# A change to a kernel

A Trainium2 kernel in raw Bass. Each change is traced through the code before it is run; then its result is given, and at the end why.

## The inputs

The reference program's inputs, by name, type and shape:

~~~text
dense_ctx: float32 [512, 16]
ids: int32 [512, 39]
tbl_0: float32 [125000, 16]
tbl_1: float32 [1000, 16]
tbl_2: float32 [1250, 16]
tbl_3: float32 [12500, 16]
tbl_4: float32 [1250, 16]
tbl_5: float32 [1000, 16]
tbl_6: float32 [125000, 16]
tbl_7: float32 [1250, 16]
tbl_8: float32 [1000, 16]
tbl_9: float32 [1000, 16]
tbl_10: float32 [1000, 16]
tbl_11: float32 [12500, 16]
tbl_12: float32 [125000, 16]
tbl_13: float32 [12500, 16]
tbl_14: float32 [1250, 16]
tbl_15: float32 [125000, 16]
tbl_16: float32 [12500, 16]
tbl_17: float32 [1250, 16]
tbl_18: float32 [1250, 16]
tbl_19: float32 [125000, 16]
tbl_20: float32 [1250, 16]
tbl_21: float32 [1250, 16]
tbl_22: float32 [12500, 16]
tbl_23: float32 [1000, 16]
tbl_24: float32 [12500, 16]
tbl_25: float32 [125000, 16]
tbl_26: float32 [1250, 16]
tbl_27: float32 [125000, 16]
tbl_28: float32 [12500, 16]
tbl_29: float32 [125000, 16]
tbl_30: float32 [125000, 16]
tbl_31: float32 [1250, 16]
tbl_32: float32 [1000, 16]
tbl_33: float32 [125000, 16]
tbl_34: float32 [1000, 16]
tbl_35: float32 [125000, 16]
tbl_36: float32 [12500, 16]
tbl_37: float32 [1250, 16]
tbl_38: float32 [12500, 16]
W_top1: float32 [272, 512]
b_top1: float32 [512]
W_top2: float32 [512, 256]
b_top2: float32 [256]
W_top3: float32 [256, 1]
L0_rec_W0: float32 [1521, 128]
L0_rec_W1: float32 [4992, 128]
~~~

## The kernel

This version passes the check below. Parts that the changes do not touch are left out, as marked.

~~~python
from contextlib import ExitStack
import concourse.bass as bass
import concourse.mybir as mybir
import numpy as np
F = 39
D = 16
B = 512
O = 128
P = 128
TILES = B // P
PARTS = 3
R = PARTS * F
PAIRS = F * (F + 1) // 2
PT = -(-PAIRS // P)
REST = PAIRS - (PT - 1) * P
REST_AT = (0, F, 2 * F)
REST_LO = 64
REST_ROWS = 96
ROWS = [P] * (PT - 1) + [REST_ROWS]
assert REST <= F and REST_AT[1] >= 32 and REST_AT[1] + REST <= REST_LO <= REST_AT[2] and REST_AT[2] + REST <= REST_ROWS
CH = 512
CB = CH // D
CPT = P // CB
CHUNKS = TILES * CPT
SUBS = CH // P
SB = P // D
GW = F + 1
STEPS = CHUNKS * PT
SPT = CPT * PT
LAG = 5
B_RING = 2
DIRECT = [[], [], [], []]
WHOLE = 2
Z_LAG = 2
Z_RING = Z_LAG + 2
LEAD = 1
RING = LAG + 2
CUTS = [[16, 32], [14, 27], [14, 27], [14, 27]]
W1_PIECES = 3
W0_AT = 2
COPY_XI = PT - 1 + LAG
TURN_XI = COPY_XI + 2
REST_XI = TURN_XI + 1
G_AT = [TURN_XI + 4 + 2 * r for r in range(CH // P)]
TURN_A = 1
REST_XT = TURN_A + 1
FILL_A = 4
LAST = STEPS - PT + G_AT[-1] + 1
SPLIT_AT = [9, 16, 23]
SPLIT_STEP = [1, 1, 2]
X_AT = [25, 26]
A_AT = 27
S2_AT = SPT - PT + G_AT[-1] + 1
S2_STEPS = [SPT - 2] * (TILES - 2) + [12]
MLP_AT = S2_AT + SPT * (TILES - 2) + 16
HID1, HID2, DC = 512, 256, 16
H1T, H2T = HID1 // P, HID2 // P
CTX_CHUNK = 6
CTX_AT = 9 * PT
CTX_ROWS = 96
XJ = 2
def direct(s):
    return s % PT in DIRECT[s // (CPT * PT)]
SPLITS = [sum(not direct(q) for q in range(s)) for s in range(STEPS)]
DIRECT_STEPS = [s for s in range(STEPS) if direct(s)]
def chunk_at(s, offset):
    i, rest = divmod(s - offset, PT)
    return i if rest == 0 and 0 <= i < CHUNKS else None
def build(nc, ids, tables, order, dense_t, w0_pair, w0_mirror, w1,
          wt1, bt1, wt2, bt2, wt3, select, ident16, ident32, out):
    f32, bf16, f32r, i32 = mybir.dt.float32, mybir.dt.bfloat16, mybir.dt.float32r, mybir.dt.int32
    ACT, ALU = mybir.ActivationFunctionType, mybir.AluOpType
    groups = [list(zip([0] + cuts, cuts + [F])) for cuts in CUTS]
    split_no = {}
    for bt in range(TILES):
        for k in range(len(groups[bt])):
            split_no[bt, k] = len(split_no)
    ctx = ExitStack()
    with ctx:
        def sb(name, shape, dt=f32):
            return ctx.enter_context(nc.sbuf_tensor(name, shape, dt))
        def bank(name):
            return ctx.enter_context(nc.psum_tensor(name, [P, 512], f32))
        def sem(name):
            return ctx.enter_context(nc.semaphore(name))
        ids_sb = sb("ids_sb", [P, TILES, F], i32)
        emb = sb("emb", [P, TILES, F * D])
        ctx_whole = emb[0:CTX_ROWS, 0:2, :].rearrange("p t c -> p (t c)")[:, 0:2 * B].rearrange("p (j c) -> p j c", j=2)
        parts = sb("parts", [P, PARTS, F * D], bf16)
        xs = sb("xs", [R, 2, P, D], bf16)
        xa = sb("xa", [P, 2, P, D])
        sel = sb("sel", [R, PT + 1, P], bf16)
        id16 = sb("id16", [P, P], bf16)
        id32 = sb("id32", [P, P])
# ... lines 95 to 97 left out
        w0p = sb("w0p", [P, PT, O])
        w0m = sb("w0m", [P, PT, O])
# ... lines 100 to 106 left out
        diag = sb("diag", [P, 2, 2, SUBS, SB, GW], f32r)
        g = sb("g", [O, 2, GW, P])
        w1_sb = sb("w1_sb", [O, F, O])
        z1 = sb("z1", [O, B])
# ... lines 111 to 113 left out
        wt1_sb = sb("wt1_sb", [P, 2, HID1])
        wt1c_sb = sb("wt1c_sb", [CTX_ROWS, HID1], f32r)
        wt2_sb = sb("wt2_sb", [P, H1T, HID2])
        wt3_sb = sb("wt3_sb", [P, H2T])
        bt1_sb = sb("bt1_sb", [P, H1T])
        bt2_sb = sb("bt2_sb", [P, H2T])
        hidden = g[:, 0, :, :].rearrange("p m b -> p (m b)")
        h1 = hidden[:, 0:H1T * B].rearrange("p (k b) -> p k b", b=B)
        h2 = hidden[:, H1T * B:(H1T + H2T) * B].rearrange("p (k b) -> p k b", b=B)
        y_sb = sb("y_sb", [1, B])
        b_bank = [bank(f"b_bank{j}") for j in range(B_RING)]
        l1_bank = [bank(f"l1_bank{j}") for j in range(2)]
        turn_bank = bank("turn_bank")
        xi_bank = bank("xi_bank")
        g_bank = bank("g_bank")
        s2_bank = bank("s2_bank")
        turn_banks = [turn_bank, xi_bank, g_bank]
        ids_in = sem("ids_in")
        consts_in = sem("consts_in")
        w0_in = sem("w0_in")
        w1_in = sem("w1_in")
        mlp_in = sem("mlp_in")
        gathered = {key: sem(f"gathered{key[0]}_{key[1]}") for key in split_no}
        ctx_zeroed = sem("ctx_zeroed")
        ctx_in = sem("ctx_in")
        ctx_rounded = sem("ctx_rounded")
        ctx_split = sem("ctx_split")
        zero_src = sem("zero_src")
        hi_cast = sem("hi_cast")
        rest1 = sem("rest1")
        mid_cast = sem("mid_cast")
        lo_cast = sem("lo_cast")
        turn_filled = [sem(f"turn_filled{k}") for k in range(3)]
        turn_taken = [sem(f"turn_taken{k}") for k in range(3)]
        chunk0_taken = sem("chunk0_taken")
        xt_hi_done = sem("xt_hi_done")
        w0_summed = sem("w0_summed")
        w0_rounded = sem("w0_rounded")
        w0_split = sem("w0_split")
        zeroed = sem("zeroed")
        ones_set = sem("ones_set")
        selected = sem("selected")
        product = sem("product")
# ... lines 157 to 185 left out
        fill = {job: (k, n) for k, jobs in enumerate(fills) for n, job in enumerate(jobs)}
        def after(sems, *job):
            k, n = fill[job]
            return sems[k], n + 1
        GATE = [0, 3 * P, B]
        MLP_MM = H1T + H2T + 1
        mlp_bank = [*b_bank, l1_bank[0], s2_bank, *b_bank]
        @block.gpsimd
        def _(pool):
            pool.wait_ge(ids_in, 16)
            for bt in range(TILES):
                for k, (lo, hi) in enumerate(groups[bt]):
                    for n in range(lo, hi):
                        nc.gpsimd.indirect_dma_start(
                            emb[:, bt, n * D:(n + 1) * D], None, tables[order[n]],
                            bass.IndirectOffsetOnAxis(ids_sb[:, bt, order[n]:order[n] + 1], 0)
                        ).then_inc(gathered[bt, k], 16)
        @block.sync
        def _(sp):
            sp.dma_start(ids_sb[:], ids).then_inc(ids_in, 16)
            sp.dma_start(sel[:], select).then_inc(consts_in, 16)
            sp.dma_start(id16[:], ident16).then_inc(consts_in, 16)
            sp.dma_start(id32[:], ident32).then_inc(consts_in, 16)
            sp.dma_start(w0p[:], w0_pair.rearrange("t p o -> p t o")).then_inc(w0_in, 16)
            sp.dma_start(w0m[:], w0_mirror.rearrange("t p o -> p t o")).then_inc(w0_in, 16)
            sp.wait_ge(zero_src, 1)
            sp.dma_start(diag[:].rearrange("p i h s b m -> p (i h s) (b m)").bitcast(f32),
                         z1[:, 0:SB * GW].unsqueeze(1).broadcast_to([P, 4 * SUBS, SB * GW])).then_inc(zeroed, 16)
            sp.dma_start(wt1_sb[:], wt1[0:2 * P, :].rearrange("(k p) h -> p k h", p=P)).then_inc(mlp_in, 16)
            sp.dma_start(wt2_sb[:], wt2.rearrange("(k p) h -> p k h", p=P)).then_inc(mlp_in, 16)
            sp.dma_start(wt3_sb[:], wt3).then_inc(mlp_in, 16)
            sp.dma_start(bt1_sb[:], bt1).then_inc(mlp_in, 16)
            sp.dma_start(bt2_sb[:], bt2).then_inc(mlp_in, 16)
            sp.wait_ge(zeroed, 16)
            sp.wait_ge(ones_set, 2)
            for i in range(CHUNKS):
                sp.wait_ge(*after(turn_taken, "xt", i, 0))
                if i >= 2:
                    sp.wait_ge(g_summed, SUBS * (i - 1))
                for b in range(SB):
                    sp.dma_start(diag[b * D:(b + 1) * D, i % 2, :, :, b, :].bitcast(f32),
                                 xt[b * D:(b + 1) * D, i % 2, :, :, :].bitcast(f32)).then_inc(diag_in[i % 2], 16)
                if i == CTX_CHUNK:
                    sp.wait_ge(ctx_zeroed, 1)
                    for lo in range(0, CTX_ROWS, 32):
                        sp.dma_start(ctx_whole[lo:lo + DC, 0, :], dense_t).then_inc(ctx_in, 16)
                        sp.dma_start(ctx_whole[lo:lo + DC, 1, :], wt1[2 * P:2 * P + DC, :]).then_inc(ctx_in, 16)
                if i < W1_PIECES:
                    m = slice(i * F // W1_PIECES, (i + 1) * F // W1_PIECES)
                    sp.dma_start(w1_sb[:, m, :], w1.rearrange("(m n) o -> n m o", n=O)[:, m, :]).then_inc(w1_in, 16)
            sp.wait_ge(y_copied, 2)
            sp.dma_start(out.rearrange("b o -> o b"), y_sb[:]).then_inc(y_out, 16)
            sp.wait_ge(y_out, 16)
        @block.scalar
        def _(act):
            def cast_hi(bt, k):
                lo, hi = (n * D for n in groups[bt][k])
                act.wait_ge(gathered[bt, k], hi - lo)
                if bt:
                    act.wait_ge(*after(turn_filled, "x", bt - 1, XJ - 1))
                nc.scalar.activation(parts[:, 0, lo:hi], emb[:, bt, lo:hi], ACT.Copy).then_inc(hi_cast, 1)
            def cast_mid(bt, k):
                lo, hi = (n * D for n in groups[bt][k])
                act.wait_ge(rest1, split_no[bt, k] + 1)
                nc.scalar.activation(parts[:, 1, lo:hi], emb[:, bt, lo:hi], ACT.Copy).then_inc(mid_cast, 1)
            def take_x(bt, k, first=0, signal=None):
                end = CB if signal else P
                act.wait_ge(*after(turn_filled, "x", bt, k))
                nc.scalar.activation(
                    xs[:, bt % 2, first:end, k * D // XJ:(k + 1) * D // XJ],
                    turn_banks[k][0:R, :].bitcast(bf16).rearrange("p (d b) -> p b d", b=P)[:, first:end, :],
                    ACT.Copy).then_inc(signal or turn_taken[k], 1)
            def take_a(i):
                bt, c = divmod(i, CPT)
                act.wait_ge(*after(turn_filled, "a", i, 0))
                k = fill["a", i, 0][0]
                nc.scalar.activation(xa[:, bt % 2, c * CB:(c + 1) * CB, :],
                                     turn_banks[k][:].rearrange("p (b d) -> p b d", d=D),
                                     ACT.Copy).then_inc(turn_taken[k], 1)
            def take_xt(i):
                act.wait_ge(*after(turn_filled, "xt", i, 0))
                if i >= 2:
                    act.wait_ge(diag_in[i % 2], 16 * SB * (i // 2))
                nc.scalar.activation(xt[:, i % 2, 0, :, 0:F],
                                     turn_bank[:, 0:SUBS * GW].rearrange("p (s m) -> p s m", m=GW)[:, :, 0:F],
                                     ACT.Copy).then_inc(xt_hi_done, 1)
            for k in range(len(groups[0])):
                cast_hi(0, k)
                cast_mid(0, k)
            act.wait_ge(w0_summed, 1)
            nc.scalar.activation(w0_hi[:], w0p[:], ACT.Copy).then_inc(w0_rounded, 1)
            take_x(0, 0, signal=chunk0_taken)
            take_a(0)
            take_x(0, 0, first=CB)
            def round_z(s):
                rows = ROWS[s % PT]
                if direct(s):
                    return
                at = SPLITS[s] % Z_RING
                act.wait_ge(product, s + 1)
                if s >= RING:
                    act.wait_ge(l1_used, s - RING + 1)
                nc.scalar.activation(z_hi[0:rows, s % RING, :], z[0:rows, at, :], ACT.Copy).then_inc(rounded, 1)
            def take_g(j):
                bt, block = divmod(j, CPT * SUBS)
                act.wait_ge(g_summed, j + 1)
                if bt >= 2 and block == 0:
                    act.wait_ge(s2_done, bt - 1)
                    act.wait_ge(z_copied, 2 * (bt - 1))
                nc.scalar.activation(g[:, bt % 2, :, block * SB:(block + 1) * SB],
                                     g_bank[:, 0:SB * GW].rearrange("p (b m) -> p m b", m=GW),
                                     ACT.Copy).then_inc(g_copied, 1)
            def take_xi(i):
                act.wait_ge(l1_used, PT * (i + 1))
                if i:
                    act.wait_ge(*after(turn_filled, "xi", i - 1, 0))
                nc.scalar.activation(xi[:], l1_bank[i % 2][:], ACT.Copy).then_inc(xi_copied, 1)
            def round_xit(i):
                act.wait_ge(*after(turn_filled, "xi", i, 0))
                if i >= 2:
                    act.wait_ge(g_summed, SUBS * (i - 1))
                nc.scalar.activation(xit_hi[:, i % 2, :], xi_bank[:], ACT.Copy).then_inc(xit_hi_done, 1)
            def relu(m, k):
                lo, hi = GATE[m:m + 2]
                if m == 0 and k == 0:
                    act.wait_ge(mlp_in, 16 * 5)
                    act.wait_ge(s2_done, TILES - 1)
                act.wait_ge(mlp_mm, MLP_MM * m + k + 1)
                h, bias, j = (h1, bt1_sb, k) if k < H1T else (h2, bt2_sb, k - H1T)
                nc.scalar.activation(h[:, j, lo:hi], mlp_bank[k][:, 0:hi - lo], ACT.Relu,
                                     bias=bias[:, j:j + 1]).then_inc(mlp_act, 1)
            for s in range(LAST):
# ... lines 318 to 333 left out
                if (i := chunk_at(s, FILL_A)) is not None and (i + 1) % CPT:
                    take_a(i + 1)
                if bt + 1 < TILES:
                    for k, at in enumerate(SPLIT_AT):
                        if v == at:
                            cast_hi(bt + 1, k)
                        if v == at + SPLIT_STEP[1]:
                            cast_mid(bt + 1, k)
                    for k, at in enumerate(X_AT):
                        if v == at:
                            take_x(bt + 1, k)
# ... lines 345 to 350 left out
        @block.vector
        def _(dve):
            def rest_hi(bt, k):
                lo, hi = (n * D for n in groups[bt][k])
                dve.wait_ge(hi_cast, split_no[bt, k] + 1)
                nc.vector.tensor_sub(emb[:, bt, lo:hi], emb[:, bt, lo:hi], parts[:, 0, lo:hi]).then_inc(rest1, 1)
            def rest_mid(bt, k):
                lo, hi = (n * D for n in groups[bt][k])
                dve.wait_ge(mid_cast, split_no[bt, k] + 1)
                if bt:
                    dve.wait_ge(*after(turn_filled, "x", bt - 1, XJ - 1))
                nc.vector.tensor_sub(parts[:, 2, lo:hi], emb[:, bt, lo:hi], parts[:, 1, lo:hi]).then_inc(lo_cast, 1)
            nc.vector.memset(z1[:, 0:SB * GW], 0.0).then_inc(zero_src, 1)
            nc.vector.memset(xt[:, :, 0, :, F:GW].bitcast(f32), 1.0).then_inc(ones_set, 1)
            nc.vector.memset(xt[:, :, 1, :, F:GW].bitcast(f32), 0.0).then_inc(ones_set, 1)
            for k in range(len(groups[0])):
                rest_hi(0, k)
                rest_mid(0, k)
            dve.wait_ge(w0_in, 32)
            nc.vector.tensor_add(w0p[:], w0p[:], w0m[:]).then_inc(w0_summed, 1)
            def take_x(first, end, signal):
                dve.wait_ge(*after(turn_filled, "x", 0, 1))
                nc.vector.tensor_copy(
                    xs[:, 0, first:end, D // XJ:D],
                    turn_banks[1][0:R, :].bitcast(bf16).rearrange("p (d b) -> p b d", b=P)[:, first:end, :]
                ).then_inc(signal, 1)
            take_x(0, CB, chunk0_taken)
            def split_w0():
                dve.wait_ge(w0_rounded, 1)
                nc.vector.tensor_sub(w0_lo[:], w0p[:], w0_hi[:].bitcast(f32)).then_inc(w0_summed, 1)
                dve.wait_ge(w0_summed, 2)
                for lo in range(0, REST_ROWS, 32):
                    w = w0_lo if lo == 32 else w0_hi
                    nc.vector.tensor_copy(w0_rest[lo:lo + 32, :], w[lo:lo + 32, PT - 1, :]).then_inc(w0_split, 1)
            def multiply(s):
                i, t = divmod(s, PT)
                bt, c = divmod(i, CPT)
                rows = ROWS[t]
                if direct(s):
                    number = s - SPLITS[s]
                    if number == 0:
                        dve.wait_ge(zeroed, 16)
                    if number >= WHOLE:
                        dve.wait_ge(l1_used, DIRECT_STEPS[number - WHOLE] + 1)
                    target = whole[number % WHOLE][0:rows, :]
                else:
                    if SPLITS[s] >= Z_RING:
                        dve.wait_ge(remainder, SPLITS[s] - Z_RING + 1)
                        dve.wait_ge(rounded, SPLITS[s] - Z_RING + 1)
                    target = z[0:rows, SPLITS[s] % Z_RING, :]
                if t == 0:
                    dve.wait_ge(*after(turn_taken, "a", i, 0))
                dve.wait_ge(selected, s + 1)
                nc.vector.tensor_tensor(target,
                                        xa[0:rows, bt % 2, c * CB:(c + 1) * CB, :].rearrange("p b d -> p (b d)"),
# ... lines 406 to 417 left out
            def rest_xit(i):
                dve.wait_ge(xit_hi_done, i + 1)
                if i >= 2:
                    dve.wait_ge(g_summed, SUBS * (i - 1))
                nc.vector.tensor_sub(xit_lo[:, i % 2, :], xi_bank[:],
                                     xit_hi[:, i % 2, :].bitcast(f32)).then_inc(turn_taken[1], 1)
            def rest_xt(i):
                dve.wait_ge(xt_hi_done, i + 1)
                if i >= 2:
                    dve.wait_ge(diag_in[i % 2], 16 * SB * (i // 2))
                nc.vector.tensor_sub(xt[:, i % 2, 1, :, 0:F],
                                     turn_bank[:, 0:SUBS * GW].rearrange("p (s m) -> p s m", m=GW)[:, :, 0:F],
                                     xt[:, i % 2, 0, :, 0:F].bitcast(f32)).then_inc(turn_taken[0], 1)
            def copy_z(bt):
                cols = slice(bt * P, (bt + 1) * P)
                dve.wait_ge(g_copied, CPT * SUBS * (bt + 1))
                nc.vector.tensor_copy(z1[:, cols], g[:, bt % 2, F, :]).then_inc(z_copied, 1)
                dve.wait_ge(s2_done, bt + 1)
                nc.vector.tensor_copy(z2[:, cols], s2_bank[:, 0:P]).then_inc(z_copied, 1)
            for s in range(LAST):
# ... lines 438 to 444 left out
                if s == CTX_AT + 1:
                    dve.wait_ge(ctx_rounded, 2)
                    for j, (part, lo) in enumerate([(dt_sb, 32), (wt1c_sb, 64)]):
                        nc.vector.tensor_sub(part[lo:lo + 32, :], ctx_whole[lo:lo + 32, j, :],
                                             part[lo:lo + 32, :].bitcast(f32)).then_inc(ctx_split, 1)
                if s == W0_AT:
                    split_w0()
# ... lines 452 to 456 left out
                    rest_xt(i)
                if bt + 1 < TILES:
                    for k, at in enumerate(SPLIT_AT):
                        if v == at + SPLIT_STEP[0]:
                            rest_hi(bt + 1, k)
                        if v == at + SPLIT_STEP[2]:
                            rest_mid(bt + 1, k)
                tile, k = divmod(s - S2_AT, SPT)
                if 0 <= tile < TILES - 1 and k == S2_STEPS[tile]:
                    copy_z(tile)
            copy_z(TILES - 1)
            for m in range(2):
                lo, hi = GATE[m:m + 2]
                dve.wait_ge(mlp_mm, MLP_MM * (m + 1))
                nc.vector.tensor_copy(y_sb[:, lo:hi], l1_bank[1][0:1, lo:hi]).then_inc(y_copied, 1)
        @block.tensor
        def _(pe):
            def turn_free(*job):
                k, n = fill[job]
                if n:
                    pe.wait_ge(turn_taken[k], n)
            def turn_x(bt, k):
                turn_free("x", bt, k)
                if k == 0:
                    pe.wait_ge(lo_cast, split_no[bt, len(groups[bt]) - 1] + 1)
                bank16 = turn_banks[k][:, :].bitcast(bf16)
                for j in range(D // XJ):
                    last = nc.tensor.transpose(bank16[0:R, j * P:(j + 1) * P],
                                               parts[:, :, :].rearrange("p k (m d) -> p (k m) d", d=D)[:, :, k * D // XJ + j],
                                               id16[:])
                last.then_inc(turn_filled[fill["x", bt, k][0]], 1)
            def features_there(i):
                bt, c = divmod(i, CPT)
                if i == 0:
                    pe.wait_ge(chunk0_taken, XJ)
                elif c == 0 or i == 1:
                    for k in range(XJ):
                        pe.wait_ge(*after(turn_taken, "x", bt, k))
            def columns(bt, c):
                return xs[:, bt % 2, c * CB:(c + 1) * CB, :].rearrange("p b d -> p (b d)")
            def fill_a(i):
                turn_free("a", i, 0)
                features_there(i)
                k = fill["a", i, 0][0]
                nc.tensor.matmul(turn_banks[k][:], sel[:, PT, :], columns(i // CPT, i % CPT),
                                 start=True, stop=True).then_inc(turn_filled[k], 1)
# ... lines 503 to 542 left out
            def turn_xi(i):
                pe.wait_ge(xi_copied, i + 1)
                turn_free("xi", i, 0)
                for r in range(SUBS):
                    last = nc.tensor.transpose(xi_bank[:, r * P:(r + 1) * P], xi[:, r * P:(r + 1) * P], id32[:])
                last.then_inc(turn_filled[fill["xi", i, 0][0]], 1)
            def g_block(j):
                i, r = divmod(j, SUBS)
                if r == 0:
                    pe.wait_ge(*after(turn_taken, "xi", i, 0))
                    pe.wait_ge(diag_in[i % 2], 16 * SB * (i // 2 + 1))
                if j:
                    pe.wait_ge(g_copied, j)
                x_hi, x_lo = (diag[:, i % 2, h, r, :, :].rearrange("p b m -> p (b m)") for h in range(2))
                y_hi, y_lo = (w[:, i % 2, r * P:(r + 1) * P] for w in (xit_hi, xit_lo))
                o = g_bank[:, 0:SB * GW]
                nc.tensor.matmul(o, y_hi, x_hi, start=True, stop=False)
                nc.tensor.matmul(o, y_hi, x_lo, start=False, stop=False)
                nc.tensor.matmul(o, y_lo, x_hi, start=False, stop=True).then_inc(g_summed, 1)
            def layer2(bt, first, end):
                if first == end:
                    return
                if first == 0:
                    if bt == 0:
                        pe.wait_ge(w1_in, 16 * W1_PIECES)
                    pe.wait_ge(g_copied, CPT * SUBS * (bt + 1))
                    if bt:
                        pe.wait_ge(z_copied, 2 * bt)
                for m in range(first, end):
                    last = nc.tensor.matmul(s2_bank[:, 0:P], w1_sb[:, order[m], :], g[:, bt % 2, m, :],
                                            start=m == 0, stop=m == F - 1)
                if end == F:
                    last.then_inc(s2_done, 1)
            def mlp1(m, k, first=True, second=True):
                lo, hi = GATE[m:m + 2]
# ... lines 578 to 588 left out
            def mlp2(m, k):
                lo, hi = GATE[m:m + 2]
                for kk in range(H1T):
                    if k == 0:
                        pe.wait_ge(mlp_act, (H1T + H2T) * m + kk + 1)
                    last = nc.tensor.matmul(mlp_bank[H1T + k][:, 0:hi - lo], wt2_sb[:, kk, k * P:(k + 1) * P],
                                            h1[:, kk, lo:hi], start=kk == 0, stop=kk == H1T - 1)
                last.then_inc(mlp_mm, 1)
            def mlp3(m):
                lo, hi = GATE[m:m + 2]
                if m:
                    pe.wait_ge(y_copied, 1)
                for k in range(H2T):
                    pe.wait_ge(mlp_act, (H1T + H2T) * m + H1T + k + 1)
                    last = nc.tensor.matmul(l1_bank[1][0:1, lo:hi], wt3_sb[:, k:k + 1], h2[:, k, lo:hi],
                                            start=k == 0, stop=k == H2T - 1)
                last.then_inc(mlp_mm, 1)
            pe.wait_ge(consts_in, 48)
            for k in range(XJ):
                turn_x(0, k)
            fill_a(0)
# ... lines 610 to 682 left out
        for at in REST_AT:
# ... lines 684 to 686 left out
def _selections(pairs):
    s = np.zeros((R, PT + 1, P), np.float32)
    for t in range(PT + 1):
        for p in range(P):
            m = pairs[t, p, 1] if t < PT else p % F
            if m >= 0:
                s[m::F, t, p] = 1.0
    return s
def kernel(**inputs):
# ... lines 696 to 699 left out
    rows = [a[f"tbl_{f}"].shape[0] for f in range(F)]
    order = sorted(range(F), key=lambda f: rows[f])
    pairs = _pairs()
    w0 = a["L0_rec_W0"]
    w0_pair = np.zeros((PT, P, O), w0.dtype)
    w0_mirror = np.zeros((PT, P, O), w0.dtype)
    for t, p in zip(*np.nonzero(pairs[:, :, 1] >= 0)):
        n, m = (order[x] for x in pairs[t, p])
        w0_pair[t, p] = w0[n * F + m]
        if n != m:
            w0_mirror[t, p] = w0[m * F + n]
    arrays = {
        "ids": np.ascontiguousarray(a["ids"].reshape(TILES, P, F).transpose(1, 0, 2)),
        "dense_t": np.ascontiguousarray(a["dense_ctx"].T),
        "w0_pair": w0_pair,
# ... lines 715 to 718 left out
        "wt2": a["W_top2"],
        "bt2": np.ascontiguousarray(a["b_top2"].reshape(H2T, P).T),
        "wt3": np.ascontiguousarray(a["W_top3"].reshape(H2T, P).T),
        "select": _selections(pairs).astype(ml_dtypes.bfloat16),
        "ident16": np.eye(P, dtype=ml_dtypes.bfloat16),
        "ident32": np.eye(P, dtype=np.float32),
    }
    arrays.update({f"tbl_{f}": a[f"tbl_{f}"] for f in range(F)})
    nc = bacc.Bacc("TRN2", target_bir_lowering=False, num_devices=1)
    aps = {k: nc.dram_tensor(k, v.shape, mybir.dt.from_np(v.dtype), kind="ExternalInput").ap()
           for k, v in arrays.items()}
    tables = [aps.pop(f"tbl_{f}") for f in range(F)]
    out = nc.dram_tensor("y", (B, 1), mybir.dt.float32, kind="ExternalOutput").ap()
    build(nc, tables=tables, order=order, out=out, **aps)
    return run_bass_kernel_spmd(nc, [arrays], core_ids=[0]).results[0]["y"]
~~~

## The check

Each version is built for the chip and then run in the instruction-level simulator with its race detector on. The run must end, and the outputs must be finite and agree with the reference within bounds. A version can fail by a data race, a semaphore race, a deadlock, NaN or inf, wrong values, a read of memory that it has not written, or a refusal by the build. The simulator fills memory that was never written with NaN and refuses most reads of bytes that still belong to an earlier tile.

## Change 1, to the kernel above

~~~diff
--- before.py
+++ after.py
@@ -35,7 +35,16 @@
 Z_RING = Z_LAG + 2
 LEAD = 1
 RING = LAG + 2
-CUTS = [[16, 32], [14, 27], [14, 27], [14, 27]]
+LOOK_P = 125
+LOOK_MAX = 1250
+LOOKS = [19, 19, 6, 6]
+LOOK_SPLIT = 9
+IDS_GROUP = 4
+CUTS = [[19, 34], [27, 34], [24, 32], [22, 30]]
+MATCH_RING = 4
+EARLY = 4
+NEXT_AT = [0, 17, 47]
+NEXT_STEPS = [20, 32, 29]
 W1_PIECES = 3
 W0_AT = 2
 COPY_XI = PT - 1 + LAG
@@ -46,8 +55,8 @@
 REST_XT = TURN_A + 1
 FILL_A = 4
 LAST = STEPS - PT + G_AT[-1] + 1
+EMBED_AT = [3, SPT + 2]
 SPLIT_AT = [9, 16, 23]
-SPLIT_STEP = [1, 1, 2]
 X_AT = [25, 26]
 A_AT = 27
 S2_AT = SPT - PT + G_AT[-1] + 1
@@ -66,11 +75,35 @@
 def chunk_at(s, offset):
     i, rest = divmod(s - offset, PT)
     return i if rest == 0 and 0 <= i < CHUNKS else None
-def build(nc, ids, tables, order, dense_t, w0_pair, w0_mirror, w1,
+def release(bt, number):
+    if bt == 0:
+        return 0
+    if bt == 1:
+        return number - EARLY + 1
+    return NEXT_AT[bt - 1] + number * NEXT_STEPS[bt - 1] // (F - LOOKS[bt])
+def build(nc, ids, row_numbers, small_tables, tables, order, dense_t, w0_pair, w0_mirror, w1,
           wt1, bt1, wt2, bt2, wt3, select, ident16, ident32, out):
     f32, bf16, f32r, i32 = mybir.dt.float32, mybir.dt.bfloat16, mybir.dt.float32r, mybir.dt.int32
     ACT, ALU = mybir.ActivationFunctionType, mybir.AluOpType
+    rows_of = [tables[f].shape[0] for f in order]
+    small = sum(n <= LOOK_MAX for n in rows_of)
+    blocks_of = [n // LOOK_P for n in rows_of[:small]]
+    classes = []
+    for n in range(small):
+        if classes and blocks_of[n] == blocks_of[classes[-1][0]]:
+            classes[-1] = (classes[-1][0], n + 1)
+        else:
+            classes.append((n, n + 1))
+    class_blocks = [blocks_of[lo] for lo, hi in classes]
+    assert LOOKS[0] == LOOKS[1] == small and LOOKS[2] == LOOKS[3] <= classes[0][1]
+    look_banks = [(0, LOOK_SPLIT), (LOOK_SPLIT, small)]
+    ids_groups = [[(lo, min(lo + IDS_GROUP, n)) for lo in range(0, n, IDS_GROUP)] for n in LOOKS]
+    ids_before = [sum(len(g) for g in ids_groups[:bt]) for bt in range(TILES + 1)]
     groups = [list(zip([0] + cuts, cuts + [F])) for cuts in CUTS]
+    looks = [(0, *classes[0]), (0, *classes[1]), (2, 0, LOOKS[2])]
+    look_class = [0, 1, 0]
+    look_blocks = [class_blocks[k] for k in look_class]
+    first_match = [sum(look_blocks[:j]) for j in range(len(looks) + 1)]
     split_no = {}
     for bt in range(TILES):
         for k in range(len(groups[bt])):
@@ -84,9 +117,10 @@
         def sem(name):
             return ctx.enter_context(nc.semaphore(name))
         ids_sb = sb("ids_sb", [P, TILES, F], i32)
-        emb = sb("emb", [P, TILES, F * D])
-        ctx_whole = emb[0:CTX_ROWS, 0:2, :].rearrange("p t c -> p (t c)")[:, 0:2 * B].rearrange("p (j c) -> p j c", j=2)
-        parts = sb("parts", [P, PARTS, F * D], bf16)
+        feat = sb("feat", [P, 2, PARTS, F * D])
+        feat_top = feat[:, :, :, :].rearrange("p s k c -> p s (k c)").bitcast(bf16).rearrange(
+            "p s (k m d h) -> p s k m d h", k=PARTS, d=D, h=2)
+        ctx_whole = feat[0:CTX_ROWS, 1, 1:3, :].rearrange("p k c -> p (k c)")[:, 0:2 * B].rearrange("p (j c) -> p j c", j=2)
         xs = sb("xs", [R, 2, P, D], bf16)
         xa = sb("xa", [P, 2, P, D])
         sel = sb("sel", [R, PT + 1, P], bf16)
@@ -121,6 +155,32 @@
         h1 = hidden[:, 0:H1T * B].rearrange("p (k b) -> p k b", b=B)
         h2 = hidden[:, H1T * B:(H1T + H2T) * B].rearrange("p (k b) -> p k b", b=B)
         y_sb = sb("y_sb", [1, B])
+        numbers = sb("numbers", [LOOK_P, sum(class_blocks)])
+        g_mem = g[:, :, :, :].rearrange("p s m b -> p (s m b)")
+        homes = [[g_mem, 2 * GW * P], [xa[:, :, :, :].rearrange("p k b d -> p (k b d)"), 2 * P * D],
+                 [w1_sb[:, :, :].rearrange("p m o -> p (m o)"), F * O], [z[:, :, :].rearrange("p k c -> p (k c)"), Z_RING * CH],
+                 [wt1_sb[:, :, :].rearrange("p k h -> p (k h)"), 2 * HID1], [wt2_sb[:, :, :].rearrange("p k h -> p (k h)"), H1T * HID2]]
+        def lodge(size):
+            home = next(h for h in homes if h[1] >= size)
+            mem = home[0][:, 0:size]
+            home[0], home[1] = home[0][:, size:], home[1] - size
+            return mem
+        table, table_top = [], []
+        for (lo, hi), c in zip(classes, class_blocks):
+            mem = lodge(PARTS * (hi - lo) * c * D)[0:LOOK_P]
+            table.append(mem.rearrange("p (k c) -> p k c", k=PARTS))
+            table_top.append(mem.bitcast(bf16).rearrange("p (k n c d h) -> p k n c d h", k=PARTS, n=hi - lo, d=D, h=2))
+        mem = lodge(2 * TILES * F)
+        ids_f = mem.rearrange("p (h c) -> p h c", h=2)
+        ids_top = mem.bitcast(bf16).rearrange("p (h t f w) -> p h t f w", h=2, t=TILES, w=2)
+        ids16 = []
+        for t, lo, hi in looks:
+            ids16.append(lodge(2 * (hi - lo) * P // 2)[0:LOOK_P].bitcast(mybir.dt.int16).rearrange(
+                "p (t n b) -> p t n b", t=2, b=P))
+        one_hot_mem = {k: [lodge((looks[k][2] - looks[k][1]) * P) for c in range(MATCH_RING)] for k in (1, 0)}
+        one_hot_mem[2] = one_hot_mem[0]
+        one_hot = [[mem[0:LOOK_P, 0:(hi - lo) * P].bitcast(bf16).rearrange("p (t n b) -> p t n b", t=2, b=P)
+                    for mem in one_hot_mem[k]] for k, (t, lo, hi) in enumerate(looks)]
         b_bank = [bank(f"b_bank{j}") for j in range(B_RING)]
         l1_bank = [bank(f"l1_bank{j}") for j in range(2)]
         turn_bank = bank("turn_bank")
@@ -128,7 +188,20 @@
         g_bank = bank("g_bank")
         s2_bank = bank("s2_bank")
         turn_banks = [turn_bank, xi_bank, g_bank]
+        ids_banks = [*l1_bank, *turn_banks]
+        looked_banks = [b_bank, l1_bank, [g_bank], [s2_bank]]
         ids_in = sem("ids_in")
+        turner_in = sem("turner_in")
+        numbers_in = sem("numbers_in")
+        table_in = [sem(f"table_in{k}") for k in range(len(classes))]
+        table_rest = sem("table_rest")
+        ids_cast = sem("ids_cast")
+        ids_rest = sem("ids_rest")
+        ids_turned = sem("ids_turned")
+        ids_taken = sem("ids_taken")
+        matched = sem("matched")
+        looked_up = sem("looked_up")
+        embedded = sem("embedded")
         consts_in = sem("consts_in")
         w0_in = sem("w0_in")
         w1_in = sem("w1_in")
@@ -139,10 +212,8 @@
         ctx_rounded = sem("ctx_rounded")
         ctx_split = sem("ctx_split")
         zero_src = sem("zero_src")
-        hi_cast = sem("hi_cast")
         rest1 = sem("rest1")
-        mid_cast = sem("mid_cast")
-        lo_cast = sem("lo_cast")
+        rest2 = sem("rest2")
         turn_filled = [sem(f"turn_filled{k}") for k in range(3)]
         turn_taken = [sem(f"turn_taken{k}") for k in range(3)]
         chunk0_taken = sem("chunk0_taken")
@@ -195,28 +266,28 @@
             pool.wait_ge(ids_in, 16)
             for bt in range(TILES):
                 for k, (lo, hi) in enumerate(groups[bt]):
-                    for n in range(lo, hi):
+                    for n in range(max(lo, LOOKS[bt]), hi):
+                        number = n - LOOKS[bt]
+                        if bt == 1 and number == 0:
+                            pool.wait_ge(looked_up, first_match[2])
+                        if (step := release(bt, number)) > 0:
+                            pool.wait_ge(product, step)
                         nc.gpsimd.indirect_dma_start(
-                            emb[:, bt, n * D:(n + 1) * D], None, tables[order[n]],
+                            feat[:, bt % 2, 0, n * D:(n + 1) * D], None, tables[order[n]],
                             bass.IndirectOffsetOnAxis(ids_sb[:, bt, order[n]:order[n] + 1], 0)
                         ).then_inc(gathered[bt, k], 16)
         @block.sync
         def _(sp):
             sp.dma_start(ids_sb[:], ids).then_inc(ids_in, 16)
+            sp.dma_start(id16[:], ident16).then_inc(turner_in, 16)
+            sp.dma_start(numbers[:], row_numbers).then_inc(numbers_in, 16)
+            for k in range(len(classes)):
+                sp.dma_start(table[k][:, 0, :], small_tables[k]).then_inc(table_in[k], 16)
+            sp.dma_start(id32[:], ident32).then_inc(consts_in, 16)
             sp.dma_start(sel[:], select).then_inc(consts_in, 16)
-            sp.dma_start(id16[:], ident16).then_inc(consts_in, 16)
-            sp.dma_start(id32[:], ident32).then_inc(consts_in, 16)
             sp.dma_start(w0p[:], w0_pair.rearrange("t p o -> p t o")).then_inc(w0_in, 16)
             sp.dma_start(w0m[:], w0_mirror.rearrange("t p o -> p t o")).then_inc(w0_in, 16)
-            sp.wait_ge(zero_src, 1)
-            sp.dma_start(diag[:].rearrange("p i h s b m -> p (i h s) (b m)").bitcast(f32),
-                         z1[:, 0:SB * GW].unsqueeze(1).broadcast_to([P, 4 * SUBS, SB * GW])).then_inc(zeroed, 16)
-            sp.dma_start(wt1_sb[:], wt1[0:2 * P, :].rearrange("(k p) h -> p k h", p=P)).then_inc(mlp_in, 16)
-            sp.dma_start(wt2_sb[:], wt2.rearrange("(k p) h -> p k h", p=P)).then_inc(mlp_in, 16)
-            sp.dma_start(wt3_sb[:], wt3).then_inc(mlp_in, 16)
-            sp.dma_start(bt1_sb[:], bt1).then_inc(mlp_in, 16)
-            sp.dma_start(bt2_sb[:], bt2).then_inc(mlp_in, 16)
-            sp.wait_ge(zeroed, 16)
+            sp.wait_ge(zeroed, 4)
             sp.wait_ge(ones_set, 2)
             for i in range(CHUNKS):
                 sp.wait_ge(*after(turn_taken, "xt", i, 0))
@@ -231,23 +302,21 @@
                         sp.dma_start(ctx_whole[lo:lo + DC, 0, :], dense_t).then_inc(ctx_in, 16)
                         sp.dma_start(ctx_whole[lo:lo + DC, 1, :], wt1[2 * P:2 * P + DC, :]).then_inc(ctx_in, 16)
                 if i < W1_PIECES:
+                    if i == 0:
+                        sp.wait_ge(looked_up, first_match[-1])
                     m = slice(i * F // W1_PIECES, (i + 1) * F // W1_PIECES)
                     sp.dma_start(w1_sb[:, m, :], w1.rearrange("(m n) o -> n m o", n=O)[:, m, :]).then_inc(w1_in, 16)
+                if i == W1_PIECES:
+                    sp.dma_start(wt1_sb[:], wt1[0:2 * P, :].rearrange("(k p) h -> p k h", p=P)).then_inc(mlp_in, 16)
+                    sp.dma_start(wt2_sb[:], wt2.rearrange("(k p) h -> p k h", p=P)).then_inc(mlp_in, 16)
+                    sp.dma_start(wt3_sb[:], wt3).then_inc(mlp_in, 16)
+                    sp.dma_start(bt1_sb[:], bt1).then_inc(mlp_in, 16)
+                    sp.dma_start(bt2_sb[:], bt2).then_inc(mlp_in, 16)
             sp.wait_ge(y_copied, 2)
             sp.dma_start(out.rearrange("b o -> o b"), y_sb[:]).then_inc(y_out, 16)
             sp.wait_ge(y_out, 16)
         @block.scalar
         def _(act):
-            def cast_hi(bt, k):
-                lo, hi = (n * D for n in groups[bt][k])
-                act.wait_ge(gathered[bt, k], hi - lo)
-                if bt:
-                    act.wait_ge(*after(turn_filled, "x", bt - 1, XJ - 1))
-                nc.scalar.activation(parts[:, 0, lo:hi], emb[:, bt, lo:hi], ACT.Copy).then_inc(hi_cast, 1)
-            def cast_mid(bt, k):
-                lo, hi = (n * D for n in groups[bt][k])
-                act.wait_ge(rest1, split_no[bt, k] + 1)
-                nc.scalar.activation(parts[:, 1, lo:hi], emb[:, bt, lo:hi], ACT.Copy).then_inc(mid_cast, 1)
             def take_x(bt, k, first=0, signal=None):
                 end = CB if signal else P
                 act.wait_ge(*after(turn_filled, "x", bt, k))
@@ -269,9 +338,24 @@
                 nc.scalar.activation(xt[:, i % 2, 0, :, 0:F],
                                      turn_bank[:, 0:SUBS * GW].rearrange("p (s m) -> p s m", m=GW)[:, :, 0:F],
                                      ACT.Copy).then_inc(xt_hi_done, 1)
-            for k in range(len(groups[0])):
-                cast_hi(0, k)
-                cast_mid(0, k)
+            def take_ids(t):
+                for j, (lo, hi) in enumerate(ids_groups[t]):
+                    act.wait_ge(ids_turned, ids_before[t] + j + 1)
+                    k = next(k for k, look in enumerate(looks) if look[0] <= t < look[0] + 2 and look[1] <= lo < look[2])
+                    nc.scalar.activation(ids16[k][:, t - looks[k][0], lo - looks[k][1]:hi - looks[k][1], :],
+                                         ids_banks[j][0:LOOK_P, 0:(hi - lo) * P].rearrange("p (n b) -> p n b", b=P),
+                                         ACT.Copy).then_inc(ids_taken, 1)
+            act.wait_ge(ids_in, 16)
+            nc.scalar.activation(ids_f[:, 0, :], ids_sb[:, :, :].rearrange("p t f -> p (t f)"),
+                                 ACT.Copy).then_inc(ids_cast, 1)
+            for t in range(TILES):
+                take_ids(t)
+            act.wait_ge(zero_src, 1)
+            for i in range(2):
+                for h in range(2):
+                    nc.scalar.activation(diag[:, i, h, :, :, :].rearrange("p s b m -> p s (b m)"),
+                                         z1[:, 0:SB * GW].unsqueeze(1).broadcast_to([P, SUBS, SB * GW]),
+                                         ACT.Copy).then_inc(zeroed, 1)
             act.wait_ge(w0_summed, 1)
             nc.scalar.activation(w0_hi[:], w0p[:], ACT.Copy).then_inc(w0_rounded, 1)
             take_x(0, 0, signal=chunk0_taken)
@@ -334,11 +418,6 @@
                 if (i := chunk_at(s, FILL_A)) is not None and (i + 1) % CPT:
                     take_a(i + 1)
                 if bt + 1 < TILES:
-                    for k, at in enumerate(SPLIT_AT):
-                        if v == at:
-                            cast_hi(bt + 1, k)
-                        if v == at + SPLIT_STEP[1]:
-                            cast_mid(bt + 1, k)
                     for k, at in enumerate(X_AT):
                         if v == at:
                             take_x(bt + 1, k)
@@ -351,23 +430,76 @@
         @block.vector
         def _(dve):
             def rest_hi(bt, k):
-                lo, hi = (n * D for n in groups[bt][k])
-                dve.wait_ge(hi_cast, split_no[bt, k] + 1)
-                nc.vector.tensor_sub(emb[:, bt, lo:hi], emb[:, bt, lo:hi], parts[:, 0, lo:hi]).then_inc(rest1, 1)
+                lo, hi = groups[bt][k]
+                cols = slice(lo * D, hi * D)
+                if lo < LOOKS[bt]:
+                    dve.wait_ge(embedded, 2 * min(bt + 1, 2) + max(bt - 1, 0))
+                if hi > LOOKS[bt]:
+                    dve.wait_ge(gathered[bt, k], 16 * (hi - max(lo, LOOKS[bt])))
+                if bt >= 2:
+                    dve.wait_ge(*after(turn_filled, "x", bt - 2, XJ - 1))
+                top = feat_top[:, bt % 2, 0, lo:hi, :, 1].rearrange("p m d -> p (m d)")
+                nc.vector.tensor_sub(feat[:, bt % 2, 1, cols], feat[:, bt % 2, 0, cols], top).then_inc(rest1, 1)
             def rest_mid(bt, k):
-                lo, hi = (n * D for n in groups[bt][k])
-                dve.wait_ge(mid_cast, split_no[bt, k] + 1)
-                if bt:
-                    dve.wait_ge(*after(turn_filled, "x", bt - 1, XJ - 1))
-                nc.vector.tensor_sub(parts[:, 2, lo:hi], emb[:, bt, lo:hi], parts[:, 1, lo:hi]).then_inc(lo_cast, 1)
+                lo, hi = groups[bt][k]
+                cols = slice(lo * D, hi * D)
+                dve.wait_ge(rest1, split_no[bt, k] + 1)
+                top = feat_top[:, bt % 2, 1, lo:hi, :, 1].rearrange("p m d -> p (m d)")
+                nc.vector.tensor_sub(feat[:, bt % 2, 2, cols], feat[:, bt % 2, 1, cols], top).then_inc(rest2, 1)
             nc.vector.memset(z1[:, 0:SB * GW], 0.0).then_inc(zero_src, 1)
             nc.vector.memset(xt[:, :, 0, :, F:GW].bitcast(f32), 1.0).then_inc(ones_set, 1)
             nc.vector.memset(xt[:, :, 1, :, F:GW].bitcast(f32), 0.0).then_inc(ones_set, 1)
+            def match(k):
+                t, lo, hi = looks[k]
+                need = ids_before[t + 1] + next(j for j, g in enumerate(ids_groups[t + 1]) if g[1] >= hi) + 1
+                first_number = sum(class_blocks[:look_class[k]])
+                for c in range(look_blocks[k]):
+                    if c == 0:
+                        dve.wait_ge(ids_taken, need)
+                    if k == 2 and c == 0:
+                        dve.wait_ge(looked_up, first_match[1])
+                    if c >= MATCH_RING:
+                        dve.wait_ge(looked_up, first_match[k] + c - MATCH_RING + 1)
+                    nc.vector.tensor_scalar(one_hot[k][c % MATCH_RING].rearrange("p t n b -> p (t n b)"),
+                                            ids16[k].rearrange("p t n b -> p (t n b)"),
+                                            numbers[:, first_number + c:first_number + c + 1], None,
+                                            ALU.is_equal).then_inc(matched, 1)
+            def split_table(k):
+                dve.wait_ge(table_in[k], 16)
+                for part in range(PARTS - 1):
+                    if part:
+                        dve.wait_ge(table_rest, 2 * k + 1)
+                    top = table_top[k][:, part, :, :, :, 1].rearrange("p n c d -> p (n c d)")
+                    nc.vector.tensor_sub(table[k][:, part + 1, :], table[k][:, part, :], top).then_inc(table_rest, 1)
+            def embed(t):
+                if t < 2:
+                    dve.wait_ge(looked_up, first_match[2])
+                    banks = look_banks
+                else:
+                    dve.wait_ge(looked_up, first_match[3])
+                    banks = [(0, LOOKS[t])]
+                    dve.wait_ge(*after(turn_filled, "x", t - 2, XJ - 1))
+                for bank, (lo, hi) in enumerate(banks):
+                    nc.vector.reduce_sum(
+                        feat[:, t % 2, 0, lo * D:hi * D].rearrange("p (n d) -> p n d", d=D),
+                        looked_banks[t][bank][:, 0:(hi - lo) * PARTS * D].rearrange("p (n k d) -> p n d k", k=PARTS, d=D),
+                        mybir.AxisListType.X).then_inc(embedded, 1)
+            dve.wait_ge(ids_cast, 1)
+            nc.vector.tensor_sub(ids_f[:, 1, :], ids_f[:, 0, :],
+                                 ids_top[:, 0, :, :, 1].rearrange("p t f -> p (t f)")).then_inc(ids_rest, 1)
+            split_table(0)
+            dve.wait_ge(numbers_in, 16)
+            match(0)
+            split_table(1)
+            match(1)
+            dve.wait_ge(w0_in, 32)
+            nc.vector.tensor_add(w0p[:], w0p[:], w0m[:]).then_inc(w0_summed, 1)
+            match(2)
+            embed(0)
+            embed(1)
             for k in range(len(groups[0])):
                 rest_hi(0, k)
                 rest_mid(0, k)
-            dve.wait_ge(w0_in, 32)
-            nc.vector.tensor_add(w0p[:], w0p[:], w0m[:]).then_inc(w0_summed, 1)
             def take_x(first, end, signal):
                 dve.wait_ge(*after(turn_filled, "x", 0, 1))
                 nc.vector.tensor_copy(
@@ -389,7 +521,7 @@
                 if direct(s):
                     number = s - SPLITS[s]
                     if number == 0:
-                        dve.wait_ge(zeroed, 16)
+                        dve.wait_ge(zeroed, 4)
                     if number >= WHOLE:
                         dve.wait_ge(l1_used, DIRECT_STEPS[number - WHOLE] + 1)
                     target = whole[number % WHOLE][0:rows, :]
@@ -457,10 +589,13 @@
                     rest_xt(i)
                 if bt + 1 < TILES:
                     for k, at in enumerate(SPLIT_AT):
-                        if v == at + SPLIT_STEP[0]:
+                        if v == at:
                             rest_hi(bt + 1, k)
-                        if v == at + SPLIT_STEP[2]:
+                        if v == at + 1:
                             rest_mid(bt + 1, k)
+                for t, at in zip((2, 3), EMBED_AT):
+                    if s == at:
+                        embed(t)
                 tile, k = divmod(s - S2_AT, SPT)
                 if 0 <= tile < TILES - 1 and k == S2_STEPS[tile]:
                     copy_z(tile)
@@ -471,6 +606,32 @@
                 nc.vector.tensor_copy(y_sb[:, lo:hi], l1_bank[1][0:1, lo:hi]).then_inc(y_copied, 1)
         @block.tensor
         def _(pe):
+            def turn_ids(t):
+                for j, (lo, hi) in enumerate(ids_groups[t]):
+                    if t:
+                        pe.wait_ge(ids_taken, ids_before[t - 1] + j + 1)
+                    for n in range(lo, hi):
+                        for h in range(2):
+                            last = nc.tensor.matmul(ids_banks[j][0:LOOK_P, (n - lo) * P:(n - lo + 1) * P],
+                                                    ids_top[:, h, t, order[n]:order[n] + 1, 1].broadcast_to([P, LOOK_P]),
+                                                    id16[:], start=h == 0, stop=h == 1)
+                    last.then_inc(ids_turned, 1)
+            def look_up(k):
+                t0, lo, hi = looks[k]
+                for c in range(look_blocks[k]):
+                    pe.wait_ge(matched, first_match[k] + c + 1)
+                    for t in range(t0, t0 + 2):
+                        banks = look_banks if t < 2 else [(0, LOOKS[t])]
+                        for n in range(lo, hi):
+                            bank = next(j for j, b in enumerate(banks) if b[0] <= n < b[1])
+                            at = (n - banks[bank][0]) * PARTS * D
+                            last = nc.tensor.matmul(looked_banks[t][bank][:, at:at + PARTS * D],
+                                                    one_hot[k][c % MATCH_RING][:, t - t0, n - lo, :],
+                                                    table_top[look_class[k]][:, :, n - lo, c, :, 1],
+                                                    start=(t, bank) not in opened,
+                                                    stop=c == look_blocks[k] - 1 and n == banks[bank][1] - 1)
+                            opened.add((t, bank))
+                    last.then_inc(looked_up, 1)
             def turn_free(*job):
                 k, n = fill[job]
                 if n:
@@ -478,11 +639,11 @@
             def turn_x(bt, k):
                 turn_free("x", bt, k)
                 if k == 0:
-                    pe.wait_ge(lo_cast, split_no[bt, len(groups[bt]) - 1] + 1)
+                    pe.wait_ge(rest2, split_no[bt, len(groups[bt]) - 1] + 1)
                 bank16 = turn_banks[k][:, :].bitcast(bf16)
                 for j in range(D // XJ):
                     last = nc.tensor.transpose(bank16[0:R, j * P:(j + 1) * P],
-                                               parts[:, :, :].rearrange("p k (m d) -> p (k m) d", d=D)[:, :, k * D // XJ + j],
+                                               feat_top[:, bt % 2, :, :, k * D // XJ + j, 1].rearrange("p k m -> p (k m)"),
                                                id16[:])
                 last.then_inc(turn_filled[fill["x", bt, k][0]], 1)
             def features_there(i):
@@ -553,6 +714,8 @@
                     pe.wait_ge(diag_in[i % 2], 16 * SB * (i // 2 + 1))
                 if j:
                     pe.wait_ge(g_copied, j)
+                else:
+                    pe.wait_ge(embedded, 5)
                 x_hi, x_lo = (diag[:, i % 2, h, r, :, :].rearrange("p b m -> p (b m)") for h in range(2))
                 y_hi, y_lo = (w[:, i % 2, r * P:(r + 1) * P] for w in (xit_hi, xit_lo))
                 o = g_bank[:, 0:SB * GW]
@@ -565,6 +728,7 @@
                 if first == 0:
                     if bt == 0:
                         pe.wait_ge(w1_in, 16 * W1_PIECES)
+                        pe.wait_ge(embedded, 6)
                     pe.wait_ge(g_copied, CPT * SUBS * (bt + 1))
                     if bt:
                         pe.wait_ge(z_copied, 2 * bt)
@@ -603,7 +767,18 @@
                     last = nc.tensor.matmul(l1_bank[1][0:1, lo:hi], wt3_sb[:, k:k + 1], h2[:, k, lo:hi],
                                             start=k == 0, stop=k == H2T - 1)
                 last.then_inc(mlp_mm, 1)
-            pe.wait_ge(consts_in, 48)
+            opened = set()
+            pe.wait_ge(turner_in, 16)
+            pe.wait_ge(ids_rest, 1)
+            for t in range(TILES):
+                turn_ids(t)
+            pe.wait_ge(table_rest, 2)
+            pe.wait_ge(ids_taken, ids_before[TILES])
+            look_up(0)
+            pe.wait_ge(table_rest, 4)
+            look_up(1)
+            look_up(2)
+            pe.wait_ge(consts_in, 32)
             for k in range(XJ):
                 turn_x(0, k)
             fill_a(0)
@@ -708,6 +883,9 @@
         w0_pair[t, p] = w0[n * F + m]
         if n != m:
             w0_mirror[t, p] = w0[m * F + n]
+    small = [n for n in sorted(rows) if n <= LOOK_MAX]
+    assert all(n % LOOK_P == 0 for n in small)
+    blocks = sorted({n // LOOK_P for n in small})
     arrays = {
         "ids": np.ascontiguousarray(a["ids"].reshape(TILES, P, F).transpose(1, 0, 2)),
         "dense_t": np.ascontiguousarray(a["dense_ctx"].T),
@@ -719,15 +897,20 @@
         "wt2": a["W_top2"],
         "bt2": np.ascontiguousarray(a["b_top2"].reshape(H2T, P).T),
         "wt3": np.ascontiguousarray(a["W_top3"].reshape(H2T, P).T),
+        "row_numbers": np.concatenate([np.arange(LOOK_P * c, dtype=np.float32).reshape(LOOK_P, c) for c in blocks], axis=1),
         "select": _selections(pairs).astype(ml_dtypes.bfloat16),
         "ident16": np.eye(P, dtype=ml_dtypes.bfloat16),
         "ident32": np.eye(P, dtype=np.float32),
     }
+    for k, c in enumerate(blocks):
+        arrays[f"small_{k}"] = np.concatenate([a[f"tbl_{f}"].reshape(LOOK_P, c * D) for f in order
+                                               if rows[f] == LOOK_P * c], axis=1)
     arrays.update({f"tbl_{f}": a[f"tbl_{f}"] for f in range(F)})
     nc = bacc.Bacc("TRN2", target_bir_lowering=False, num_devices=1)
     aps = {k: nc.dram_tensor(k, v.shape, mybir.dt.from_np(v.dtype), kind="ExternalInput").ap()
            for k, v in arrays.items()}
     tables = [aps.pop(f"tbl_{f}") for f in range(F)]
+    small_tables = [aps.pop(f"small_{k}") for k in range(len(blocks))]
     out = nc.dram_tensor("y", (B, 1), mybir.dt.float32, kind="ExternalOutput").ap()
-    build(nc, tables=tables, order=order, out=out, **aps)
+    build(nc, tables=tables, small_tables=small_tables, order=order, out=out, **aps)
     return run_bass_kernel_spmd(nc, [arrays], core_ids=[0]).results[0]["y"]
~~~

### Trace

1. The diff, in order.
- Constants: LOOKS = [19, 19, 6, 6], LOOK_SPLIT = 9, new CUTS, MATCH_RING = 4, NEXT_AT, EMBED_AT = [3, 30]; SPLIT_STEP goes.
- `release` gates gathers by `product`. `build` gains row_numbers and small_tables, classes, looks, ids_groups.
- `emb` and `parts` become `feat` [P, 2, 3, 624] f32 with bf16 high-half view `feat_top`; `ctx_whole` moves to slot 1, planes 1 and 2.
- `lodge` places tables, ids_f, ids16 and one_hot inside g, xa, w1_sb, z, wt1_sb, wt2_sb.
- `ids_banks` = l1 banks, turn_bank, xi_bank, g_bank; `looked_banks` = b_bank, l1_bank, [g_bank], [s2_bank].
- Semaphores: hi_cast, mid_cast, lo_cast out; turner_in, table_in, ids_*, matched, looked_up, embedded, rest2 in.
- Pool: gathers only n >= LOOKS[bt]. Sync: reordered loads; the diag fill leaves; weights wait for lookups.
- Act: ids copies, diag zeroing. DVE: match, split_table, embed, new rest_hi and rest_mid.
- PE: turn_ids, look_up, two `embedded` waits, consts_in 32. Host: row_numbers, small_k.

2. Gather counts. Tile 0 groups are (0,19), (19,34), (34,39); group 0 has no gather and rest_hi waits only `embedded` 2. Tile 1 group (0,27) has 8 gathers and waits 16 * (27 - 19) = 128. Tile 2 group (0,24) has 18 and waits 288. Each matches the increments.

3. Slot reuse in `feat`. Tile 2 gathers overwrite slot 0 plane 0 from `release(2, 0)` = 17. PT = 7 and SPT = 28, so product 17 follows multiply(0), which waited for "a" 0, which followed the tile 0 transposes through chunk0_taken. Tile 3 starts at 47, past step 28, where tile 1's transposes were needed. The gathers close. embed(2) and embed(3) wait `turn_filled` for "x" of t - 2.

4. `ctx_whole` and tile 3: rest_hi(3, 0) writes slot 1 plane 1 at s = 56 + 9 = 65. The context subtraction on DVE is at s = 64, after `ctx_rounded` 2. The zeroing of ctx_whole is on left-out lines, so its place is not judged.

5. The ids path. fp32 ids split into a truncated bf16 top and a remainder; an id up to 1249 has 11 bits, so the two tops hold it exactly. The stationary operand is one ids column broadcast to 125, the moving operand is id16, so each output row is the ids of the tile. `start=h == 0` clears bits bank-wide, but each earlier column pair is already complete. Banks of tile t wait for `ids_taken` of tile t - 1; look_up waits for all ids_taken. Closed.

6. Matching. row_numbers[p, c] = p * blocks + c agrees with `reshape(LOOK_P, c * D)`. Ring: block c >= 4 waits `looked_up` first_match[k] + c - 3, the reader of that slot. Look 2 shares look 0's memory and waits first_match[1], all of look 0. The comparison is fp32 on numbers below 2048, legal and exact.

7. Accumulation in looked_banks. Bank columns: 9 * 48 = 432, 10 * 48 = 480, 6 * 48 = 288, all within 512. Only the first matmul of a bank carries `start`; later columns find clear bits and overwrite, then add. The Trainium skill's page on PSUM gives this as a sound idiom.

8. Lodged memory. w1_sb is loaded after `looked_up` first_match[-1]; wt1 and wt2 later on the same queue, at i = 3. xa is written by take_a, after fill_a on PE, later than every look_up. g is written only after g_summed. Closed.

9. diag zeroing by Act after zero_src gives zeroed 4; sync waits 4 before any diag DMA. Act reaches it after take_ids, which needs ids_rest, turner_in and PE. No cycle.

10. Lifetime of the lookup banks. b_bank and l1_bank are read by embed(0) and embed(1), ahead of rest_hi(0, 0) on the DVE queue; PE proceeds past turn_x only on rest2. Closed. s2_bank: layer2 starts at S2_AT = 45, embed(3) is at s = 30, and PE waits `embedded` 6. Closed.

11. g_bank holds tile 2's features 0 to 5 from look_up(2) until embed(2) at s = 3. PE guards the first g_block with `embedded` 5. Is that the first later writer of g_bank? `turn_banks = [turn_bank, xi_bank, g_bank]`, and fill_a writes `turn_banks[k][:]`, all 512 columns with `start=True`, with `k = fill["a", i, 0][0]`. The `fills` table is left out, so the bank must be derived.

12. Derivation from printed lines. Both "x" jobs use turn_banks[0] and [1]; "xt" is read from turn_bank and signals turn_taken[0]; "xi" is in xi_bank and signals turn_taken[1]. Only "a" is left for the third bank and its semaphore pair. For "a" 0, bank 0 is excluded: Act issues `take_x(0, 0, signal=chunk0_taken)`, `take_a(0)`, then `take_x(0, 0, first=CB)`, and only that last one signals turn_taken[0], so waiting for bank 0 would be a cycle in the passing kernel. Bank 1 likewise has only its chunk 0 part taken by the printed DVE line before the loop. Bank 2 is free with no wait, which is what this order is built for.

13. Consequence with "a" 0 in g_bank. PE order is look_up(2), turn_x(0, 0), turn_x(0, 1), fill_a(0). features_there(0) waits only chunk0_taken, and turn_free for the bank's first job waits for nothing. fill_a(0) overwrites all 512 columns. DVE runs multiply(0), which waits for "a" 0 taken, before embed(2) at s = 3. embed(2) therefore sums 288 columns of "a" data into feat[:, 0, 0, 0:96].

14. Is this a race instead? The wait on take_a orders the read after fill_a, and fill_a follows look_up(2) on the same PE queue. The accesses are ordered and every byte is written, so the detector has nothing to report. The values are finite sums; tile 2 gets wrong features 0 to 5. Were only a later "a" (i = 1, near s = 4) in that bank, PE would overwrite it without any printed wait on `embedded`, giving a race with embed(2).

15. Other operands. The look_up moving operand is [125, 3, 16] strided against a two-dimensional 48-column output; the element counts agree. `reduce_sum` reads a single PSUM input and writes SBUF in fp32. The gain of feat over emb plus parts is 14976 - 13728 = 1248 bytes plus `numbers`, small.

16. Forecast. Step 13 is the finding: tile 2's lookups stand in a bank that the first "a" job reuses before embed(2). It is deterministic and finite, so wrong values come ahead of the race variant. The remaining doubt is the unprinted `fills`; should "a" never use the third bank, g_bank is covered by `pe.wait_ge(embedded, 5)` and the version would pass.

Verdict before the run: it gives wrong values (chance of passing: 27 in 100).

### Result

The version failed with a data race.

~~~text
RaceCondition: Single-core race (core 0)
WRITE(feat) without proper synchronization with prior op READ(feat) which is DVE instruction #211, but this WRITE is only synchronized with DVE instructions through #210.
Prior Instruction I-1975 : DVE TensorTensor wait:S[ctx_rounded]>=2 out=[dt.float32r@dt_sb_set+16384:[[512, 32], [1, 512]]] in=[dt.float32@feat_set+122304:[[3744, 32], [1, 512]], dt.float32@dt_sb_set+16384:[[512, 32], [1, 512]]] op=AluOpType.subtract  update:S[ctx_split]++1
Current Instruction I-1993 : DVE TensorTensor wait:S[turn_filled1]>=4 out=[dt.float32@feat_set+2496:[[3744, 128], [1, 352]]] in=[dt.float32@feat_set+1872:[[3744, 128], [1, 352]], dt.bfloat16@feat_set+3745:[[7488, 128], [2, 352]]] op=AluOpType.subtract  update:S[rest1]++1
~~~

## Trying a fix

The current write is `rest_hi(3, 0)` at step 65: offset 2496 = 1872 + 624, slot 1, plane 1, 22 * 16 = 352 columns. The prior read, at offset 122304 = 32 * 3744 + 2496, is the step 64 subtraction from `ctx_whole`. Step 4 orders them only by queue; its write can start before that read completes, and no wait covers #211. The moved `ctx_whole` set this off. `rest_hi` must wait for `ctx_split` 2; that covers all groups and the following `rest_mid`.

Steps 11 to 13 name a second slip: "a" 0 likely overwrites `g_bank` before `embed(2)`. The message's `turn_filled1` count 4 fits x, xi 0, xi 1, x, leaving no "a" 0 there. Embedding before the loop, with `fill_a(0)` waiting for `embedded` 5, mends it without another bank.

~~~diff
--- before.py
+++ after.py
@@ -56,5 +56,5 @@
 FILL_A = 4
 LAST = STEPS - PT + G_AT[-1] + 1
-EMBED_AT = [3, SPT + 2]
+EMBED_AT = SPT + 2
 SPLIT_AT = [9, 16, 23]
 X_AT = [25, 26]
@@ -439,4 +439,6 @@
                 if bt >= 2:
                     dve.wait_ge(*after(turn_filled, "x", bt - 2, XJ - 1))
+                if bt == TILES - 1:
+                    dve.wait_ge(ctx_split, 2)
                 top = feat_top[:, bt % 2, 0, lo:hi, :, 1].rearrange("p m d -> p (m d)")
                 nc.vector.tensor_sub(feat[:, bt % 2, 1, cols], feat[:, bt % 2, 0, cols], top).then_inc(rest1, 1)
@@ -508,4 +510,5 @@
                 ).then_inc(signal, 1)
             take_x(0, CB, chunk0_taken)
+            embed(2)
             def split_w0():
                 dve.wait_ge(w0_rounded, 1)
@@ -594,7 +597,6 @@
                         if v == at + 1:
                             rest_mid(bt + 1, k)
-                for t, at in zip((2, 3), EMBED_AT):
-                    if s == at:
-                        embed(t)
+                if s == EMBED_AT:
+                    embed(3)
                 tile, k = divmod(s - S2_AT, SPT)
                 if 0 <= tile < TILES - 1 and k == S2_STEPS[tile]:
@@ -658,4 +660,6 @@
             def fill_a(i):
                 turn_free("a", i, 0)
+                if i == 0:
+                    pe.wait_ge(embedded, 5)
                 features_there(i)
                 k = fill["a", i, 0][0]
~~~

Both context reads count in `ctx_split`, so every tile 3 remainder write is ordered after them. `embed(2)` waits for the last tile 0 transpose, which the PE issues before `fill_a(0)`, so the new wait closes no cycle; 2 + 2 + 1 gives 5. No space is added. The remaining risk is a left-out access to `ctx_whole` or a later fault that the stopped run hid. A pass is more likely than not. Chance of passing: 80 in 100.

The patched version passed the check.

The run confirms that all five edits together pass; the patched version was not run on a chip. Of the five, the wait for `ctx_split` 2 is the one that removes the reported race, and it does so for the check. "can start before that read completes" holds only for the checker's order: the j = 1 subtraction lies between the two. The `g_bank` hunks rest on a guess at the left-out `fills`, and no run tested them alone. They put `embed(2)` ahead of `fill_a(0)`, where change 1 ran it at s = 3.

## Why change 1 failed

The rule comes from the message: for this checker, program order on DVE does not order a read before a later write, so a wait or an explicit drain must. In the passing kernel `ctx_whole` lay in `emb[..., 0:2, ...]` and tile 3's `rest_hi` wrote `emb[:, 3]`, so the pair could not meet. The hazard that the Trainium skill's VectorE page reports as measured is a read after a write in consecutive DVE ops; this pair is a read and then a write, with another DVE op between.

On a chip. Only the checker objects to this; by the code and the pages no harm to the result on a chip follows (not run).

The trace in hindsight. Step 4 went wrong: it put the two DVE instructions at s = 64 and s = 65 and stopped, taking queue order for the order that the checker demands. `ctx_split` stood in no printed DVE wait before the write. Step 16 was false: it said that the version would pass if "a" never used the third bank, yet this race does not depend on that bank.

Steps 11 to 13 named another fault, "a" 0 in `g_bank` ahead of `embed(2)`. It is likely real, but no run shows it by itself. Step 12 overreached on bank 1, where nothing printed makes a cycle; the message's count for `turn_filled1` is better evidence, though it still rests on the order of left-out calls. The patched version reads the bank before `fill_a(0)`, wherever "a" 0 lies.

To carry over. When a scratch view moves from a buffer with a region for each tile into a slot that tiles share, find the next writer of those bytes and the semaphore wait that covers every earlier reader, even when both run on DVE, because this checker does not accept program order there.
